# A change to a kernel

A Trainium2 kernel in Tile. Each change is traced through the code before it is run; then its result is given, and at the end why.

## The inputs

The reference program's inputs, by name, type and shape:

~~~text
x: float32 [32, 256, 256]
ctx_1024: float32 [32, 256, 256]
mask_1x1xSxS2_ik0: int32 [1, 1, 256, 256]
L0_attn_Wqa: float32 [256, 64]
L0_attn_Wqb: float32 [64, 256]
L0_attn_Wkva: float32 [256, 32]
L0_attn_Wkvb: float32 [32, 128]
L0_attn_Wout: float32 [256, 256]
L0_attn_bout: float32 [256]
L0_xattn_wq: float32 [256, 256]
L0_xattn_bq: float32 [256]
L0_xattn_wk: float32 [256, 256]
L0_xattn_bk: float32 [256]
L0_xattn_wv: float32 [256, 256]
L0_xattn_bv: float32 [256]
L0_xattn_wo: float32 [256, 256]
L0_xattn_bo: float32 [256]
L0_ffn_w1: float32 [1024, 256]
L0_ffn_b1: float32 [1024]
L0_ffn_w2: float32 [256, 1024]
L0_ffn_b2: float32 [256]
~~~

## The kernel

This version passes the check below.

~~~python
from contextlib import ExitStack
import numpy as np
import concourse.bass as bass
import concourse.tile as tile
from concourse import mybir
from concourse.masks import make_identity
from concourse._compat import with_exitstack
F32 = mybir.dt.float32
F32R = mybir.dt.float32r
BF16 = mybir.dt.bfloat16
F16 = mybir.dt.float16
F8 = mybir.dt.float8e4
I32 = mybir.dt.int32
AF = mybir.ActivationFunctionType
ALU = mybir.AluOpType
AX = mybir.AxisListType
PSUM = bass.MemoryType.PSUM
B, S, E = 32, 256, 256
H, KVH, D = 16, 4, 16
QL, KVL, FF = 64, 32, 1024
P = 128
G = 4
HB = 32
TOK = 2 * S
NI = B * S // TOK
NT = TOK // P
EC = E // P
FC = FF // P
SCALE = D ** -0.5
NEG_CAUSAL = -1.0e30
NEG_MASK = -float(2 ** 32)
LOWEST = -3.0e38
EPS = 1e-5
@with_exitstack
def decoder_layer(
    ctx: ExitStack,
    tc: tile.TileContext,
    x, ctxT, mask,
    w_a, w_q, w_k, w_v, w_out, b_out,
    x_wq, x_bq, x_wk, x_bk, x_wv, x_bv, x_wo, x_bo,
    f_w1, f_b1, f_w2, f_b2,
    cossin, ones2, low, sel,
    out,
):
    nc = tc.nc
    const = ctx.enter_context(tc.tile_pool(name="const", bufs=1))
    act = ctx.enter_context(tc.tile_pool(name="act", bufs=2))
    sm = ctx.enter_context(tc.tile_pool(name="sm", bufs=2))
    p_sc = ctx.enter_context(tc.tile_pool(name="p_sc", bufs=3, space=PSUM))
    p_mm = ctx.enter_context(tc.tile_pool(name="p_mm", bufs=2, space=PSUM))
    def mm_bank(name):
        return p_mm.tile([P, 512], F32, tag="mm", name=name)
    def two_banks(name):
        return p_sc.tile([P, 2, 512], F32, tag="sc", name=name)
    def fetch(t, src):
        nc.sync.dma_start(out=t, in_=src)
        return t
    def load(name, src):
        return fetch(const.tile(list(src.shape), src.dtype, name=name), src)
    def load_x(i):
        xt = act.tile([P, NT, E], F32, tag="x", name=f"x_{i}", bufs=5)
        return fetch(xt, x[i * TOK : (i + 1) * TOK, :].rearrange("(t p) e -> p t e", p=P))
    def load_ctx(i):
        ct = act.tile([P, EC, TOK], F32, tag="ctxT", name=f"ctxT_{i}", bufs=1)
        return fetch(ct, ctxT[:, i * TOK : (i + 1) * TOK].rearrange("(c p) t -> p c t", p=P))
    half = const.tile([P, NT], F32, name="half")
    nc.vector.memset(half, -0.5)
    ident = const.tile([P, P], F32, name="ident")
    make_identity(nc, ident)
    first = load_x(0)
    wa_sb = load("wa_sb", w_a)
    bout_sb = load("bout_sb", b_out)
    wk_f = fetch(sm.tile([P, 2, E], F32, tag="hl", name="wk_f"), w_k)
    wq_f = fetch(sm.tile([P, 2, E], F32, tag="hl", name="wq_f"), w_q)
    cs_sb = load("cs_sb", cossin)
    wv_f = fetch(sm.tile([P, KVH * D], F32, tag="ms", name="wv_f"), w_v)
    low_sb = load("low_sb", low)
    ones2_f = fetch(sm.tile([P, P], F32, tag="ms", name="ones2_f"), ones2)
    sel_f = fetch(act.tile([4 * H, 4, P], F32, tag="oT", name="sel_f"), sel)
    wk_s = const.tile([P, 2, E], F32R, name="wk_s")
    wq_s = [const.tile([P, 2, E], F32R, name=f"wq_{h}") for h in "hl"]
    wv_s = const.tile([P, KVH * D], F32R, name="wv_s")
    ones2_sb = const.tile([P, P], F32R, name="ones2_sb")
    sel_sb = const.tile([4 * H, 4, P], F32R, name="sel_sb")
    causal_qk = const.tile([P, 2, S], BF16, name="causal_qk")
    ident_h = const.tile([P, P], BF16, name="ident_h")
    mb_qk = const.tile([P, 2, S], BF16, name="mb_qk")
    mb_kq = const.tile([P, 2, S], BF16, name="mb_kq")
    keep = const.tile([P, S], F32, name="keep")
    w2_q = const.tile([P, FC, E], F8, name="w2_q")
    b2_q = const.tile([P, E], F16, name="b2_q")
    def latent_weights():
        nc.scalar.copy(wq_s[0], wq_f)
        nc.gpsimd.tensor_tensor(wq_s[1], wq_f, wq_s[0].bitcast(F32), ALU.subtract)
        for w, f in ((wk_s, wk_f), (wv_s, wv_f)):
            hi = sm.tile(list(f.shape), F32R, tag="t", name="hi_w")
            nc.scalar.copy(hi, f)
            nc.vector.scalar_tensor_tensor(w, hi.bitcast(F32), low_sb, f, ALU.mult, ALU.add)
    def score_constants():
        nc.vector.tensor_copy(ones2_sb, ones2_f)
        nc.gpsimd.tensor_copy(sel_sb, sel_f)
        tri_f = sm.tile([P, 2, S], F32, tag="t", name="tri_f")
        nc.gpsimd.memset(tri_f, 0.0)
        for c in range(2):
            nc.gpsimd.affine_select(
                out=tri_f[:, c, :], in_=tri_f[:, c, :], compare_op=ALU.is_ge, fill=NEG_CAUSAL,
                base=c * P, pattern=[[-1, S]], channel_multiplier=1,
            )
        nc.vector.tensor_copy(causal_qk, tri_f)
    def striped(name, shape, n, column):
        tiles = []
        for i in range(n):
            t = const.tile(shape, F32, name=f"{name}_{i}")
            nc.gpsimd.memset(t, 0.0)
            if column is not None:
                nc.gpsimd.memset(t[:, :, :, column : column + 1], 1.0)
            tiles.append(t)
        return tiles
    maxima = striped("maxima", [P, 2, 4, HB], 3, None)
    v_self = striped("v_self", [P, NT, KVH, HB], 1, 1)[0]
    v_cross = striped("v_cross", [P, NT, H, HB], 1, 1)[0]
    mask_t = act.tile([P, 2, 2, S], F32, tag="xn", name="mask_t")
    mask_sb = mask_t[:, 0].bitcast(I32)
    w2_f = [
        act.tile([P, FC // 2, E], F32, tag=tag, name=f"w2_f{h}", bufs=1)
        for h, tag in enumerate(("hq", "xnF"))
    ]
    b2_f = sm.tile([P, E], F32, tag="y16", name="b2_f")
    later = {}
    for name, src in (
        ("xwk", x_wk), ("xbk", x_bk), ("xwv", x_wv), ("xbv", x_bv), ("wout", w_out),
        ("xwq", x_wq), ("xbq", x_bq), ("xwo", x_wo), ("xbo", x_bo), ("w1", f_w1), ("b1", f_b1),
    ):
        later[name] = (const.tile(list(src.shape), src.dtype, name=f"{name}_sb"), src)
    xwk_sb, xbk_sb, xwv_sb, xbv_sb, wout_sb, xwq_sb, xbq_sb, xwo_sb, xbo_sb, w1_sb, b1_sb = (
        t for t, _ in later.values()
    )
    def fetch_later(*names):
        for n in names:
            fetch(*later[n])
    def fetch_mask():
        fetch(mask_sb, mask.rearrange("(c p) k -> p c k", p=P))
    def fetch_w2(h):
        fetch(w2_f[h], f_w2[:, h * FC // 2 : (h + 1) * FC // 2, :])
        if h == 1:
            fetch(b2_f, f_b2)
    def cross_mask():
        nc.vector.tensor_copy(ident_h, ident)
        masked = mask_t[:, 1]
        nc.vector.tensor_scalar(masked, mask_sb, 0.0, None, ALU.is_equal)
        allm = sm.tile([P, 2], F32, tag="ve", name="allm")
        nc.vector.tensor_reduce(allm, masked, AX.X, ALU.min)
        keep_c = sm.tile([P, 2], F32, tag="ve", name="keep_c")
        nc.vector.tensor_scalar(keep_c, allm, -1.0, 1.0, ALU.mult, ALU.add)
        keep_t = act.tile([P, 3, P], F32, tag="oT", name="keep_t")
        nc.vector.memset(keep_t[:, 2], 1.0)
        for c in range(2):
            nc.vector.tensor_scalar(
                masked[:, c, :], masked[:, c, :], keep_c[:, c : c + 1], NEG_MASK,
                ALU.mult, ALU.mult,
            )
            nc.vector.tensor_scalar(
                keep_t[:, c], keep_t[:, 2], keep_c[:, c : c + 1], None, ALU.mult
            )
        nc.vector.tensor_copy(mb_qk, masked)
        return masked, keep_t
    def cross_mask_rows(masked):
        ps = mm_bank("ps_mb")
        for kc in range(2):
            for qc in range(2):
                nc.tensor.transpose(
                    ps[:, kc * S + qc * P : kc * S + (qc + 1) * P],
                    masked[:, qc, kc * P : (kc + 1) * P], ident,
                )
        nc.vector.tensor_copy(mb_kq.rearrange("p c q -> p (c q)"), ps)
    def kept_rows(keep_t):
        ps = mm_bank("ps_keep")
        for c in range(2):
            nc.tensor.matmul(
                ps[:, c * P : (c + 1) * P], keep_t[:, c], ident, start=True, stop=True
            )
        nc.vector.tensor_copy(keep, ps[:, :S])
    def quantized(h):
        nc.vector.tensor_copy(
            w2_q[:, h * FC // 2 : (h + 1) * FC // 2, :], w2_f[h], saturate=False
        )
        if h == 1:
            nc.vector.tensor_copy(b2_q, b2_f)
    class Norm:
        def __init__(self, xin, name):
            self.x, self.name = xin, name
            self.stats = sm.tile([P, NT, 6], F32, tag="stats", name=f"stats_{name}")
            self.mv = sm.tile([P, NT, 2], F32, tag="mv", name=f"mv_{name}")
            self.ve = sm.tile([P, NT], F32, tag="ve", name=f"ve_{name}")
            self.rstd = sm.tile([P, NT], F32, tag="rstd", name=f"rstd_{name}")
            self.xn = act.tile([P, NT, E], F32, tag="xn", name=f"xn_{name}")
        def moments(self, t2):
            two = slice(2 * t2, 2 * t2 + 2)
            for t in range(2 * t2, 2 * t2 + 2):
                nc.vector.bn_stats(self.stats[:, t, :], self.x[:, t, :])
                nc.vector.bn_aggr(self.mv[:, t, :], self.stats[:, t, :])
            nc.gpsimd.tensor_scalar(self.ve[:, two], self.mv[:, two, 1], EPS, None, ALU.add)
            nc.gpsimd.tensor_tensor(self.rstd[:, two], self.ve[:, two], half[:, two], ALU.pow)
        def scaled(self, t2, row):
            two = slice(2 * t2, 2 * t2 + 2)
            for t in range(2 * t2, 2 * t2 + 2):
                nc.vector.tensor_scalar(
                    self.xn[:, t, :], self.x[:, t, :], self.mv[:, t, 0:1],
                    self.rstd[:, t : t + 1], ALU.subtract, ALU.mult,
                )
            if row is not None:
                nc.gpsimd.tensor_tensor(
                    self.x[:, two, :], self.x[:, two, :],
                    row.unsqueeze(1).to_broadcast([P, 2, E]), ALU.add,
                )
    def transposed(xn, xnT, c, name):
        ps = mm_bank(f"ps_T_{name}_{c}")
        for t in range(NT):
            nc.tensor.transpose(ps[:, t * P : (t + 1) * P], xn[:, t, c * P : (c + 1) * P], ident)
        nc.scalar.copy(xnT[:, c, :], ps)
    def spread(job, t, part, e):
        queue = nc.scalar if job.first and e == 1 else nc.sync
        queue.dma_start(out=t, in_=part[e * 64 : (e + 1) * 64])
    def queries(job, c, hl):
        for e in range(2):
            g = 2 * c + e
            t = act.tile([P, TOK], F32R, tag=f"q{g}{job.set}", name=f"q{g}_{job.name}", bufs=1)
            rows = t.bitcast(F32).rearrange("(r s) t -> s r t", s=2)
            for s in range(2):
                spread(job, rows[s], hl[:, s, :].bitcast(F32), e)
            job.q[g] = t
    def keys(job, c, hl):
        for e in range(2):
            g = 2 * c + e
            t = act.tile([P, 2, TOK], F32R, tag=f"k{g}{job.set}", name=f"k{g}_{job.name}", bufs=1)
            rows = t.bitcast(F32).rearrange("(r s) h t -> s r h t", s=2)
            for s in range(2):
                spread(job, rows[s], hl.bitcast(F32), e)
            job.k[g] = [t[:, h, :] for h in range(2)]
    def halves(name):
        return sm.tile([P, 2, TOK], F32R, tag="hl", name=f"hl_{name}")
    def split(name, r):
        hl = halves(name)
        nc.scalar.copy(hl[:, 0, :], r)
        nc.gpsimd.tensor_tensor(hl[:, 1, :], r, hl[:, 0, :].bitcast(F32), ALU.subtract)
        return hl
    def rope(name, parts, a, b, r):
        ps = mm_bank(f"ps_r_{name}")
        for m in range(2):
            for n, w in enumerate(parts):
                nc.tensor.matmul(
                    ps[:, m * S : (m + 1) * S], w[:, m, :], a[:, b * S : (b + 1) * S],
                    start=(n == 0), stop=(n == len(parts) - 1),
                )
        t = sm.tile([P, 2, S], F32, tag="t", name=f"t_{name}")
        nc.vector.tensor_tensor(t, ps.rearrange("p (m s) -> p m s", m=2), cs_sb, ALU.mult)
        nc.gpsimd.tensor_tensor(r[:, b * S : (b + 1) * S], t[:, 0, :], t[:, 1, :], ALU.add)
    def dense_pair(ps, t2, lhs, w, chunks):
        for t in range(2):
            for c in range(chunks):
                o = (2 * t2 + t) * P
                nc.tensor.matmul(
                    ps[:, t * E : (t + 1) * E], lhs[:, c, o : o + P], w[:, c, :],
                    start=(c == 0), stop=(c == chunks - 1),
                )
    class Job:
        def __init__(self, name, n, causal):
            self.name, self.set, self.causal, self.first = name, n % 2, causal, n == 0
            self.q, self.k = {}, {}
            self.num = {}
            self.mx, self.nmT, self.wT = {}, {}, {}
    units = [(g, b) for g in range(G) for b in range(2)]
    turn = [0]
    def row_max(job, u):
        g, b = units[u]
        mx = maxima[turn[0] % len(maxima)]
        turn[0] += 1
        pts = [two_banks(f"s1_{job.name}_{u}_{hp}") for hp in range(2)]
        for c in range(2):
            w = (c + 1) * P if job.causal else S
            for n, k_ in enumerate(job.k[g]):
                for j in range(4):
                    r = j * HB
                    nc.tensor.matmul(
                        pts[j // 2][:, j % 2, c * S : c * S + w],
                        job.q[g][r : r + HB, b * S + c * P : b * S + (c + 1) * P],
                        k_[r : r + HB, b * S : b * S + w],
                        start=(c == 0 and n == 0), stop=(c == 1 and n == 1),
                    )
        m = sm.tile([P, 2, 4], F32, tag="m", name=f"m_{job.name}_{u}")
        for j in range(4):
            for c in range(2):
                w = (c + 1) * P if job.causal else S
                ms = sm.tile([P, S], F32, tag="ms", name=f"ms_{job.name}_{u}_{j}_{c}")
                nc.vector.tensor_tensor_reduce(
                    ms[:, :w], pts[j // 2][:, j % 2, c * S : c * S + w],
                    (causal_qk if job.causal else mb_qk)[:, c, :w],
                    1.0, LOWEST, ALU.add, ALU.max, m[:, c, j : j + 1],
                )
        nc.vector.tensor_scalar(mx.bitcast(F32R)[:, :, :, 0], m, -1.0, None, ALU.mult)
        nc.vector.scalar_tensor_tensor(
            mx[:, :, :, 1], m, -1.0, mx[:, :, :, 0], ALU.mult, ALU.subtract
        )
        job.mx[u] = mx
    def max_rows(job, u):
        mx = job.mx.pop(u)
        ps = mm_bank(f"ps_max_{job.name}_{u}")
        for c in range(2):
            nc.tensor.transpose(
                ps[:, c * P : (c + 1) * P], mx[:, c].rearrange("p j r -> p (j r)"), ident
            )
        nmT = sm.tile([P, S], F32R, tag="nmT", name=f"nmT_{job.name}_{u}")
        nc.scalar.copy(nmT, ps[:, :S])
        job.nmT[u] = nmT
    def weigh(job, u):
        g, b = units[u]
        nmT = job.nmT.pop(u)
        pts = [two_banks(f"s2_{job.name}_{u}_{hp}") for hp in range(2)]
        for c in range(2):
            q0 = c * P if job.causal else 0
            kc = slice(b * S + c * P, b * S + (c + 1) * P)
            for n in range(3):
                for j in range(4):
                    r = j * HB
                    nc.tensor.matmul(
                        pts[j // 2][:, j % 2, c * S : c * S + S - q0],
                        job.k[g][n][r : r + HB, kc] if n < 2 else ones2_sb[r : r + HB, :],
                        job.q[g][r : r + HB, b * S + q0 : (b + 1) * S]
                        if n < 2 else nmT[r : r + HB, q0:S],
                        start=(c == 0 and n == 0), stop=(job.causal and c == 1 and n == 2),
                    )
        n = S + P if job.causal else 2 * S
        job.wT[u] = []
        for hp, pt in enumerate(pts):
            if not job.causal:
                for jj in range(2):
                    nc.tensor.matmul(
                        pt[:, jj, :], ident_h, mb_kq.rearrange("p c x -> p (c x)"),
                        start=False, stop=True,
                    )
            wT = sm.tile([P, 2, 2 * S], F32, tag=f"wT{hp}", name=f"wT_{job.name}_{u}_{hp}")
            nc.scalar.activation(wT[:, :, :n], pt[:, :, :n], AF.Exp, scale=SCALE)
            if job.causal:
                for jj in range(2):
                    o = wT[:, jj, :].rearrange("p (c x) -> p c x", c=4)[:, ::2, :]
                    nc.gpsimd.affine_select(
                        out=o, in_=o, compare_op=ALU.is_ge, fill=0.0, base=0,
                        pattern=[[0, 2], [1, P]], channel_multiplier=-1,
                    )
            job.wT[u].append(wT)
    def values(job, u):
        g, b = units[u]
        av = mm_bank(f"av_{job.name}_{u}")
        wTs = job.wT.pop(u)
        for c in range(2):
            q0 = c * P if job.causal else 0
            for j in range(4):
                head = g if job.causal else 4 * g + j
                nc.tensor.matmul(
                    av[j * HB : (j + 1) * HB, q0:S],
                    job.v[:, 2 * b + c, head, :],
                    wTs[j // 2][:, j % 2, c * S : c * S + S - q0],
                    start=(c == 0), stop=(c == 1),
                )
        if b == 0:
            job.num[g] = sm.tile([P, TOK], F32, tag="num", name=f"num_{job.name}_{g}", bufs=3)
        nc.scalar.copy(job.num[g][:, b * S : (b + 1) * S], av[:, :S])
        if b == 1:
            gather(job, g, job.num.pop(g))
    def gather(job, g, num):
        if g == 0:
            job.oT = act.tile([P, EC, TOK], F32, tag="oT", name=f"oT_{job.name}")
            job.den = sm.tile([2 * H, S], F32, tag="den", name=f"den_{job.name}")
        for b in range(2):
            nc.sync.dma_start(
                out=job.den[b * H + 4 * g : b * H + 4 * g + 4, :],
                in_=num[1::HB, b * S : (b + 1) * S],
            )
        nc.sync.dma_start(
            out=job.oT[g % 2 * 64 : g % 2 * 64 + 64, g // 2, :],
            in_=num.rearrange("(r s) t -> s r t", s=2)[0],
        )
    def invert(job):
        job.rec_f = sm.tile([2 * H, S], F32, tag="rec", name=f"rec_{job.name}", bufs=1)
        nc.vector.reciprocal(job.rec_f, job.den)
        job.rec = sm.tile([4 * H, S], F32R, tag="rechl", name=f"rechl_{job.name}", bufs=1)
        nc.scalar.copy(job.rec[: 2 * H], job.rec_f)
    def lower(job):
        hi = job.rec[: 2 * H].bitcast(F32)
        nc.vector.tensor_tensor(job.rec[2 * H :], job.rec_f, hi, ALU.subtract)
    def divide(job, c):
        ps = mm_bank(f"ps_d_{job.name}_{c}")
        for b in range(2):
            nc.tensor.matmul(
                ps[:, b * S : (b + 1) * S], sel_sb[:, 2 * c + b, :], job.rec,
                start=True, stop=True,
            )
        nc.vector.tensor_tensor(job.oT[:, c, :], ps, job.oT[:, c, :], ALU.mult)
    jobs, steps = [], []
    order = [("a", 0), ("a", 1)]
    for i in range(NI - 2):
        order += [("x", i), ("a", i + 2)]
    order += [("x", NI - 2), ("x", NI - 1)]
    where = {}
    for n, (kind, i) in enumerate(order):
        job = Job(f"{kind}{i}", n, kind == "a")
        where[kind, i] = (8 * n, job)
        steps += [(job, u) for u in range(8)]
    places = {}
    def at(pos, fn):
        places.setdefault(round(2 * pos), []).append(fn)
    def entries(i):
        s0, ja = where["a", i]
        c0, jx = where["x", i]
        st = {}
        tight = i in (0, NI - 1)
        def load():
            st["x"] = first if i == 0 else load_x(i)
        def ln(name, t2, pos, gap):
            def moments():
                if t2 == 0:
                    st["norm"] = Norm(st["x"], f"{name}{i}")
                st["norm"].moments(t2)
            def scaled():
                st["norm"].scaled(t2, {"a": bout_sb, "x": xbo_sb, "f": None}[name])
                if t2 == 1:
                    tag = "xnF" if name == "f" else "xnT"
                    st["xnT"] = act.tile([P, EC, TOK], F32, tag=tag, name=f"xnT_{name}{i}", bufs=1)
            at(pos, moments)
            at(pos + gap, scaled)
        def tr(name, c):
            return lambda: transposed(st["norm"].xn, st["xnT"], c, f"{name}{i}")
        def lat():
            ps = mm_bank(f"ps_lat_{i}")
            for c in range(EC):
                nc.tensor.matmul(
                    ps[: QL + KVL, :], wa_sb[:, c, :], st["xnT"][:, c, :],
                    start=(c == 0), stop=(c == EC - 1),
                )
            hl = halves(f"lat_{i}")
            n = QL + KVL
            nc.scalar.copy(hl[:n, 0, :], ps[:n])
            nc.vector.tensor_tensor(hl[:n, 1, :], ps[:n], hl[:n, 0, :].bitcast(F32), ALU.subtract)
            hl = hl.bitcast(F32)
            st["lq"] = sm.tile([P, TOK], F32R, tag="lq", name=f"lq_{i}", bufs=1)
            st["lk"] = sm.tile([P, TOK], F32R, tag="lk", name=f"lk_{i}", bufs=1)
            for s in range(4):
                nc.sync.dma_start(
                    out=st["lk"].bitcast(F32)[s * KVL : (s + 1) * KVL], in_=hl[QL:n, s % 2, :]
                )
            for s in range(2):
                nc.sync.dma_start(
                    out=st["lq"].bitcast(F32)[s * QL : (s + 1) * QL], in_=hl[:QL, s, :]
                )
        def rotated(kind, c, b):
            def run():
                if b == 0:
                    st["r"] = sm.tile([P, TOK], F32, tag="r", name=f"r{kind}_{i}_{c}")
                parts = [w[:, :, c * P : (c + 1) * P] for w in (wq_s if kind == "q" else [wk_s])]
                rope(f"{kind}{i}_{c}_{b}", parts, st["l" + kind], b, st["r"])
                if b == 1:
                    (keys if kind == "k" else queries)(ja, c, split(f"{kind}{i}_{c}", st["r"]))
            return run
        def value():
            ja.v = v_self
            ps = mm_bank(f"ps_v_{i}")
            for t in range(NT):
                nc.tensor.matmul(
                    ps[:, t * KVH * D : (t + 1) * KVH * D],
                    st["lk"][:, t * P : (t + 1) * P], wv_s, start=True, stop=True,
                )
            nc.scalar.copy(
                ja.v[:, :, :, 0::2],
                ps[:, : NT * KVH * D].rearrange("p (t h d) -> p t h d", t=NT, h=KVH),
            )
        def out_proj(job, w, t2):
            def run():
                ps = mm_bank(f"ps_o_{job.name}_{t2}")
                dense_pair(ps, t2, job.oT, w, EC)
                y = st["x"][:, 2 * t2 : 2 * t2 + 2, :].rearrange("p t e -> p (t e)")
                nc.vector.tensor_tensor(y, ps, y, ALU.add)
            return run
        def ctx_in():
            st["ctx"] = load_ctx(i)
        def xkey(c):
            def run():
                ps = mm_bank(f"ps_xk_{i}_{c}")
                for k in range(EC):
                    nc.tensor.matmul(
                        ps, xwk_sb[:, k, c * P : (c + 1) * P], st["ctx"][:, k, :],
                        start=(k == 0), stop=(k == EC - 1),
                    )
                hl = halves(f"xk{i}_{c}")
                b = xbk_sb[:, c : c + 1]
                nc.scalar.activation(hl[:, 0, :], ps, AF.Identity, bias=b)
                nc.vector.scalar_tensor_tensor(
                    hl[:, 1, :], ps, b, hl[:, 0, :].bitcast(F32), ALU.add, ALU.subtract
                )
                keys(jx, c, hl)
            return run
        def xvalue(t2):
            def run():
                jx.v = v_cross
                ps = mm_bank(f"ps_xv_{i}_{t2}")
                dense_pair(ps, t2, st["ctx"], xwv_sb, EC)
                for t in range(2):
                    nc.vector.tensor_tensor(
                        jx.v[:, 2 * t2 + t, :, 0::2],
                        ps[:, t * E : (t + 1) * E].rearrange("p (h d) -> p h d", h=H),
                        xbv_sb.rearrange("p (h d) -> p h d", h=H), ALU.add,
                    )
            return run
        def xquery(c):
            def run():
                ps = mm_bank(f"ps_xq_{i}_{c}")
                for k in range(EC):
                    nc.tensor.matmul(
                        ps, xwq_sb[:, k, c * P : (c + 1) * P], st["xnT"][:, k, :],
                        start=(k == 0), stop=(k == EC - 1),
                    )
                r = sm.tile([P, TOK], F32, tag="r", name=f"rx_{i}_{c}")
                nc.vector.scalar_tensor_tensor(
                    r.rearrange("p (b s) -> p b s", b=2),
                    ps.rearrange("p (b s) -> p b s", b=2), xbq_sb[:, c : c + 1],
                    keep.unsqueeze(1).to_broadcast([P, 2, S]), ALU.add, ALU.mult,
                )
                queries(jx, c, split(f"xq{i}_{c}", r))
            return run
        def hidden(f):
            def run():
                if f == 0:
                    st["hq"] = act.tile([P, FC, TOK], F8, tag="hq", name=f"hq_{i}", bufs=1)
                ps = mm_bank(f"ps_h_{i}_{f}")
                for c in range(EC):
                    nc.tensor.matmul(
                        ps, w1_sb[:, c, f * P : (f + 1) * P], st["xnT"][:, c, :],
                        start=(c == 0), stop=(c == EC - 1),
                    )
                nc.scalar.activation(
                    st["hq"][:, f, :], ps, AF.Relu, bias=b1_sb[:, f : f + 1], saturate=False
                )
            return run
        def final(t2):
            def run():
                ps = mm_bank(f"ps_y_{i}_{t2}")
                dense_pair(ps, t2, st["hq"], w2_q, FC)
                y16 = sm.tile([P, 2, E], F16, tag="y16", name=f"y16_{i}_{t2}")
                nc.vector.tensor_tensor(
                    y16, ps.rearrange("p (t e) -> p t e", t=2),
                    b2_q.unsqueeze(1).to_broadcast([P, 2, E]), ALU.add,
                )
                y = st["x"][:, 2 * t2 : 2 * t2 + 2, :]
                nc.gpsimd.tensor_tensor(y, y, y16, ALU.add)
                o = i * TOK + 2 * t2 * P
                nc.sync.dma_start(
                    out=out[o : o + 2 * P, :].rearrange("(t p) e -> p t e", p=P), in_=y
                )
            return run
        if i == 0:
            p = dict(load=-16, ln=-11, tr=-9, lat=-8, k0=-7, q0=-6, k1=0, q1=1, v=2)
        elif i == 1:
            p = dict(load=-9, ln=-8, tr=-5.5, lat=-5, k0=-4, q0=-3, k1=-2, q1=-1, v=2.5)
        else:
            p = dict(load=-16, ln=-11, tr=-9, lat=-8, k0=-7, q0=-6, k1=-5, q1=-4, v=-3)
        at(s0 + p["load"], load)
        for c in range(EC):
            ln("a", c, s0 + p["ln"] + c / 2, 1)
            at(s0 + p["tr"] + c / 2, tr("a", c))
            for b in range(2):
                for kind in "kq":
                    at(s0 + p[f"{kind}{c}"] + b / 2, rotated(kind, c, b))
        at(s0 + p["lat"], lat)
        at(s0 + p["v"], value)
        o = s0 + (12.5 if tight else 14)
        at(o - (1 if tight else 2), lambda: invert(ja))
        at(o - (0.5 if tight else 1.5), lambda: lower(ja))
        for t2 in range(2):
            at(o - 0.5 if tight else o - 1 + t2 / 2, lambda c=t2: divide(ja, c))
            at(o + t2 / 2, out_proj(ja, wout_sb, t2))
            ln("x", t2, o + t2 / 2, 0.5 if tight else 1)
        q = o + 2.5 if tight else c0 - 6.5
        for c in range(EC):
            at(o + 2 - tight / 2 + c / 2, tr("x", c))
            at(q + c / 2, xquery(c))
            at(c0 - 5.5 + c / 2, xkey(c))
            at(c0 + 2.5 if i == NI - 1 else c0 - 4.5 + c / 2, xvalue(c))
        at(c0 - 10, ctx_in)
        late = i >= NI - 2
        spots = (17.5, 18.5, 19.5, 20.5, 21.5, 23, 23.5, 25)
        if late:
            spots = [17 + f / 2 for f in range(FC)]
        at(c0 + 12, lambda: invert(jx))
        at(c0 + 12.5, lambda: lower(jx))
        for t2 in range(2):
            at(c0 + 13 + t2 / 2, lambda c=t2: divide(jx, c))
            at(c0 + 14 + t2 / 2, out_proj(jx, xwo_sb, t2))
            ln("f", t2, c0 + 14 + t2 / 2, 1)
            at(c0 + 16 + t2 / 2, tr("f", t2))
            at(c0 + (21 if late else 28.5) + t2 / 2, final(t2))
        for f, p in enumerate(spots):
            at(c0 + p, hidden(f))
    for i in range(NI):
        entries(i)
    at(-8, latent_weights)
    at(-5, score_constants)
    at(-1, fetch_mask)
    at(0.5, lambda: fetch_later("xwk", "xbk", "xwv", "xbv"))
    at(2.5, lambda: fetch_later("wout", "xwq", "xbq", "xwo", "xbo"))
    for h in range(2):
        at(4 + h, lambda h=h: fetch_w2(h))
    at(6, lambda: fetch_later("w1", "b1"))
    found = []
    at(4, lambda: found.extend(cross_mask()))
    at(5, lambda: cross_mask_rows(found[0]))
    at(5.5, lambda: kept_rows(found[1]))
    for h in range(2):
        at(7.5 + h, lambda h=h: quantized(h))
    ctx.enter_context(tc.manual_schedule(engines={mybir.EngineType.PE, mybir.EngineType.SP}))
    n = len(steps)
    for p in range(min(places), max(places) + 1):
        s, b = p // 2, p % 2
        got = lambda lag: steps[s - lag] if s >= 0 and 0 <= s - lag < n else None
        if b == 0:
            if got(0):
                row_max(*got(0))
            if got(1):
                max_rows(*got(1))
        else:
            if got(2):
                weigh(*got(2))
            if got(3):
                values(*got(3))
        for fn in places.get(p, []):
            fn()
def _column(b):
    return np.ascontiguousarray(b.reshape(-1, P).T)
def _chunks(w):
    return np.ascontiguousarray(w.reshape(-1, P, w.shape[1]).transpose(1, 0, 2))
def _swap(w):
    return w.reshape(w.shape[0], -1, 2)[:, :, ::-1].reshape(w.shape)
def _both(w):
    return np.ascontiguousarray(np.stack([w, _swap(w)], axis=1))
def _constants():
    inv = (np.float32(1.0) / np.float32(10000.0) ** (np.arange(0, D, 2, dtype=np.float32) / np.float32(D))).astype(np.float32)
    f = np.outer(np.arange(S, dtype=np.float32), inv).astype(np.float32)
    cs = np.zeros((P // D, D, 2, S), np.float32)
    c, s = np.cos(f).T, np.sin(f).T
    cs[:, 0::2, 0], cs[:, 1::2, 0] = c, c
    cs[:, 0::2, 1], cs[:, 1::2, 1] = -s, s
    sel = np.zeros((2, 2, 2, 8, 2, 2, 8, D), np.float32)
    for b in range(2):
        for c in range(2):
            for h in range(8):
                sel[:, b, c, h, c, b, h] = 1.0
    low = np.zeros((P, 1), np.float32)
    low[2 * KVL :] = -1.0
    ones2 = np.zeros((4, HB, P), np.float32)
    ones2[:, :2] = 1.0
    return {"cossin": cs.reshape(P, 2, S), "ones2": ones2.reshape(P, P), "low": low, "sel": sel.reshape(4 * H, 4, P)}
def _layout(a):
    wkvb = a["L0_attn_Wkvb"].reshape(KVL, KVH, D, 2)
    every = lambda b: np.ascontiguousarray(np.broadcast_to(b, (P, b.shape[0])))
    return {
        "x": a["x"].reshape(B * S, E),
        "ctxT": np.ascontiguousarray(a["ctx_1024"].reshape(B * S, E).T),
        "mask": a["mask_1x1xSxS2_ik0"].reshape(S, S),
        "w_a": _chunks(np.concatenate([a["L0_attn_Wqa"], a["L0_attn_Wkva"]], axis=1)),
        "w_q": np.tile(_both(a["L0_attn_Wqb"]), (2, 1, 1)),
        "w_k": np.tile(_both(np.repeat(wkvb[..., 0], H // KVH, axis=1).reshape(KVL, H * D)), (4, 1, 1)),
        "w_v": np.tile(wkvb[..., 1].reshape(KVL, KVH * D), (4, 1)),
        "w_out": _chunks(a["L0_attn_Wout"]),
        "b_out": every(a["L0_attn_bout"]),
        "x_wq": _chunks(a["L0_xattn_wq"].T),
        "x_bq": _column(a["L0_xattn_bq"]),
        "x_wk": _chunks(a["L0_xattn_wk"].T),
        "x_bk": _column(a["L0_xattn_bk"]),
        "x_wv": _chunks(a["L0_xattn_wv"].T),
        "x_bv": every(a["L0_xattn_bv"]),
        "x_wo": _chunks(a["L0_xattn_wo"].T),
        "x_bo": every(a["L0_xattn_bo"]),
        "f_w1": _chunks(a["L0_ffn_w1"].T),
        "f_b1": np.ascontiguousarray(a["L0_ffn_b1"].reshape(FC, P).T),
        "f_w2": _chunks(a["L0_ffn_w2"].T),
        "f_b2": every(a["L0_ffn_b2"]),
        **_constants(),
    }
def kernel(**inputs):
    import concourse.bacc as _bacc
    from concourse.bass_utils import run_bass_kernel_spmd as _run
    arrays = _layout({k: np.asarray(v) for k, v in inputs.items()})
    nc = _bacc.Bacc("TRN2", target_bir_lowering=False, num_devices=1)
    feeds, args = {}, []
    for name, v in arrays.items():
        v = np.ascontiguousarray(v)
        feeds[f"in_{name}"] = v
        args.append(
            nc.dram_tensor(f"in_{name}", v.shape, mybir.dt.from_np(v.dtype), kind="ExternalInput").ap()
        )
    args.append(nc.dram_tensor("out_y", (B * S, E), F32, kind="ExternalOutput").ap())
    with tile.TileContext(nc) as tc:
        decoder_layer(tc, *args)
    r = _run(nc, [feeds], core_ids=[0])
    return r.results[0]["out_y"].reshape(B, S, E)
~~~

## The check

Each version is built for the chip and then run in the instruction-level simulator with its race detector on. The run must end, and the outputs must be finite and agree with the reference within bounds. A version can fail by a data race, a semaphore race, a deadlock, NaN or inf, wrong values, a read of memory that it has not written, or a refusal by the build. The simulator fills memory that was never written with NaN and refuses most reads of bytes that still belong to an earlier tile. Tile gives a tile its slot at its first write; tiles of one tag take their slots in the order in which the code first writes them, while other ready work may be reordered; a deadlock over slots is found when the kernel is built. The race detector takes semaphore waits and drains, with what follows from them, as order. Queue order serves between TensorE's matmuls and transposes, except in the row-tile case below; on another engine it does not order a compute instruction's write after an earlier compute instruction's read, whatever the distance. It also counts as data races, when nothing orders them, two engines on one PSUM bank and 32-partition quadrant, reads included; two matmuls from different row tiles of one tiling mode into one bank and quadrant; and two Pool instructions in which different Q7 cores both read or both write the same 16 partitions, the cores being counted from each operand's start partition. A wait on an engine's compute instruction covers its earlier compute instructions. Most reads of SBUF or PSUM bytes last written under another tensor's name are refused, padding included.

## Change 1, to the kernel above

~~~diff
--- before.py
+++ after.py
@@ -615,7 +615,7 @@
     at(5.5, lambda: kept_rows(found[1]))
     for h in range(2):
         at(7.5 + h, lambda h=h: quantized(h))
-    ctx.enter_context(tc.manual_schedule(engines={mybir.EngineType.PE, mybir.EngineType.SP}))
+    ctx.enter_context(tc.manual_schedule(engines={mybir.EngineType.PE, mybir.EngineType.DVE, mybir.EngineType.Pool, mybir.EngineType.SP}))
     n = len(steps)
     for p in range(min(places), max(places) + 1):
         s, b = p // 2, p % 2
~~~

### Trace

1. There is one hunk. The `manual_schedule` engine set grows from PE and SP to PE, DVE, Pool and SP. No buffer, bank, tag, shape or index changes. The affected objects are the DVE and Pool queue orders inside the loop over `places`, and through them the release time of every slot. ScalarE stays free.

2. What the argument means is not printed. The reading taken is that a listed engine keeps the code's order. Data dependences are taken from that order anyway, so the values stay the same. The danger is a slot: a tile's first write may precede, in code order, the last read of the tile whose slot it needs. A free engine can step round that and a fixed one cannot.

3. `hl`, two slots, first trip. `wk_f` and `wq_f` fill both before the loop. At position -8 `entries(0)` registered `lat` before `at(-8, latent_weights)`, so `lat` comes first. Its `nc.scalar.copy(hl[:n, 0, :], ps[:n])` needs a third `hl` slot, and DVE's next instruction, the subtract into `hl[:n, 1, :]`, waits for that copy. `wk_f` is released only after the `scalar_tensor_tensor` of `latent_weights`, now behind that subtract on DVE. Is this a cycle?

4. The other slot: `wq_f` is read by `nc.scalar.copy(wq_s[0], wq_f)` on free ScalarE and by `nc.gpsimd.tensor_tensor(wq_s[1], wq_f, ...)` on Pool. Earlier Pool work is memsets, the identity, the a0 moments and the `bout_sb` row adds; none needs `hl`. So `wq_f` frees without DVE. `lat` proceeds if any free slot serves, and locks if slots rotate strictly.

5. Which rule holds? The passing kernel can be used. At 15, x0's `xquery(0)` runs, then a2's `tr` (s0 = 24, -9) puts `ps_T_a2_0` in an `mm` bank. Its ScalarE copy needs the single `xnT` slot, still held by `xnT_x0` until `xquery(1)` at 15.5. PE order there is `av`, then `ps_xq_0_1`. With two banks, strict rotation would give `ps_xq_0_1` the bank held by `ps_T_a2_0`, whose copy waits on that very matmul: a deadlock in a version that passes. So any free slot serves, and step 3 is no cycle. After `lat`, DVE reaches the `wk_f` instruction, freeing that slot for `hl_k0` at -6.5.

6. The `xnT` inversion itself under the new order: between the two `xquery` calls, DVE and Pool carry no instruction that reads `xnT_a2`; `lat` of a2 is at 16. It closes.

7. `xn`, two slots. `mask_t` is written at -1 and last read at 5. `xn_a0` is done at -8.5, `xn_a1` is written at 1 and read to 3, `xn_x0` is written at 13, `xn_a2` at 14. Steady state modulo 16: x 7 to 8.5, a 14 to 15.5, f 15 to 0.5 of the next period. At most two are live. The small Norm tiles start one position earlier and also never exceed two. `allm` and `keep_c` at 4 follow `ve_a1`, finished at 0.5.

8. `oT`, two slots: `sel_f` is released by the Pool copy at -5, `keep_t` lives 4 to 5.5, `oT_a0` 4.5 to 13, `oT_a1` from 12.5, `oT_x0` from 20.5. Later jobs start every 8 steps and live 10. `rec` and `rechl` have one slot each: s0+12 to s0+13.5, next job 8 later. For a0, at 12, `lower` is registered before both `divide` calls.

9. `ms` and `t`: `wv_f` and `ones2_f` are read at -8 and -5, before `row_max` at 0; `tri_f` follows the q0 ropes, whose `t` tiles are consumed in their own function. `r`, `m`, `y16` and the `sc` banks are also consumed locally.

10. Last trips: x14 starts at 240, x15 at 248. `hq_14` lives 257 to 261.5 and `hq_15` starts at 265; `xnF` is read to 260.5 and rewritten at 264. x15's `xvalue` at 250.5 follows x14's last `values` in the same position. No inversion.

11. Races: the hunk adds no operand and no access. Tile generates the semaphores for whatever order results, PSUM bank conflicts included. The Pool operands in the loop still start at partition 0. Space is unchanged.

12. The riskiest spot is `lat` ahead of `latent_weights` with DVE fixed; `nc.gpsimd.tensor_tensor(wq_s[1], wq_f, ...)` closes it by freeing one `hl` slot without DVE. The residue is a deadlock should the allocator treat that slot otherwise. The forecast is a pass.

Verdict before the run: it passes the check (chance of passing: 70 in 100).

### Result

The version passed the check.

## Why change 1 passed

A near version deadlocked:

~~~text
DeadlockException: Deadlock detected!
Tile hl_lat_0_178 (needed by I-179, InstTensorCopy from kernel.py::442) is waiting for a slot of tag 'hl' of pool 'sm' (bufs=2); all of that tag's slots are held by wk_f_83, wq_f_85.
If the tiles on a line above must be live at the same time, raise bufs= for their tag or give some of them another tag.
  line 700, in kernel: with tile.TileContext(nc) as tc:
~~~

From that version to this one:

~~~diff
--- before.py
+++ after.py
@@ -220,5 +220,5 @@
         nc.scalar.copy(xnT[:, c, :], ps)
     def spread(job, t, part, e):
-        queue = nc.sync
+        queue = nc.scalar if job.first and e == 1 else nc.sync
         queue.dma_start(out=t, in_=part[e * 64 : (e + 1) * 64])
     def queries(job, c, hl):
@@ -616,5 +616,5 @@
     for h in range(2):
         at(7.5 + h, lambda h=h: quantized(h))
-    ctx.enter_context(tc.manual_schedule(engines={mybir.EngineType.PE, mybir.EngineType.SP, mybir.EngineType.Activation}))
+    ctx.enter_context(tc.manual_schedule(engines={mybir.EngineType.PE, mybir.EngineType.DVE, mybir.EngineType.Pool, mybir.EngineType.SP}))
     n = len(steps)
     for p in range(min(places), max(places) + 1):
~~~

The tightest place is position -8. `lat` is registered before `latent_weights`, and `wk_f` and `wq_f` hold both `hl` slots. The near version put `Activation` in the `manual_schedule` set. Its message has `hl_lat_0_178` waiting, needed by an `InstTensorCopy`, with both slots held by `wk_f_83` and `wq_f_85`. In code order the first write of that tile is `nc.scalar.copy(hl[:n, 0, :], ps[:n])`. Releasing `wq_f` needs `nc.scalar.copy(wq_s[0], wq_f)`, and releasing `wk_f` needs `nc.scalar.copy(hi, f)`. Both stand later on the same engine, so with ScalarE held in code order neither slot can free.

Here `Activation` is out of the set, so ScalarE may run the `wq_f` copy first. Pool, now fixed, has nothing ahead of `nc.gpsimd.tensor_tensor(wq_s[1], wq_f, ...)` that needs an `hl` slot, so `wq_f` is released. DVE, also fixed, waits in `lat`'s subtract and holds back `wk_f`, but one free slot suffices. The passing kernel before the change was protected the same way, by leaving ScalarE free.

The deciding rule comes from the message and the code: a tile's first write must not stand, on engines held in code order, ahead of work that every release of its tag's slots needs. No run of a set holding both `Activation` and `DVE` is shown.

On a chip. No chip run of this version is shown, and a pass in the simulator leaves that open.

The trace in hindsight. The forecast was right. Steps 3 and 4 decided it: the lock on `hl` was found, and `wq_f` is freed by free ScalarE and Pool without DVE. Step 9 is false in "`r`, `m`, `y16` and the `sc` banks are also consumed locally": `rotated` makes `r` at `b == 0` and reads it through `split` at `b == 1`, half a position later, and `b2_f`, of tag `y16`, is fetched at 5 and read at 8.5. Neither crowds its tag. Step 8's "s0+12 to s0+13.5" omits a0 and a15, where it is s0+11.5 to s0+12, and its "live 10" omits a15, whose `oT` lives 8.5. Step 7's "one position earlier" is half a position for x0 and x15, whose gap is 0.5; the count of two still holds. Step 11 is too broad in "PSUM bank conflicts included": two TensorE writes from different row tiles into one bank of one tile get queue order only, but the PE order is not touched here. Step 2 rested on a guess about `manual_schedule`; the near message agrees with it. The pass settles the doubt in step 12 about the allocator.

To carry over. When engines are added to a fixed-order set, take each tile whose first write waits for a slot and check that at least one holder has no remaining access that stands, on a fixed engine, behind that write or behind an instruction that waits for it, and none that depends on such work.
